# A change to a kernel

A Trainium2 kernel in raw Bass. Each change is traced through the code before it is run; then its result is given, and at the end why.

## The inputs

From the reference program:

~~~python
kernel_name = 'mk_decoder_preln_d1_seqx_r4_8a4c88'
~~~

The reference program's inputs, by name, type and shape:

~~~text
x: float32 [4, 1024, 256]
ctx_1024: float32 [4, 154, 256]
L0_attn_W_in: float32 [256, 1024]
L0_attn_conv_w: float32 [512, 4]
L0_attn_conv_b: float32 [512]
L0_attn_W_x: float32 [512, 32]
L0_attn_W_dt: float32 [512, 512]
L0_attn_b_dt: float32 [512]
L0_attn_A_log: float32 [512, 16]
L0_attn_D: float32 [512]
L0_attn_W_out: float32 [512, 256]
L0_xattn_hW: float32 [256, 256]
L0_xattn_hb: float32 [256]
L0_xattn_cW: float32 [256, 256]
L0_xattn_cb: float32 [256]
L0_xattn_qW: float32 [256, 256]
L0_xattn_qb: float32 [256]
L0_xattn_kW: float32 [256, 256]
L0_xattn_kb: float32 [256]
L0_xattn_vW: float32 [256, 256]
L0_xattn_vb: float32 [256]
L0_xattn_oW: float32 [256, 256]
L0_xattn_ob: float32 [256]
L0_ffn_norm_weight: float32 [256]
L0_ffn_gate_weight: bfloat16 [8, 256]
L0_ffn_gate_bias: bfloat16 [8]
L0_ffn_mlp1_weight: bfloat16 [8, 512, 256]
L0_ffn_mlp1_bias: bfloat16 [8, 512]
L0_ffn_mlp2_weight: bfloat16 [8, 256, 256]
L0_ffn_mlp2_bias: bfloat16 [8, 256]
~~~

## The kernel

This version passes the check below. Parts that the changes do not touch are left out, as marked.

~~~python
from contextlib import ExitStack
import concourse.bass as bass
from concourse import mybir
F32 = mybir.dt.float32
BF16 = mybir.dt.bfloat16
U32 = mybir.dt.uint32
ACT = mybir.ActivationFunctionType
ALU = mybir.AluOpType
AX_X = mybir.AxisListType.X
P = 128
HALF = 512
EPS = 1e-5
LIMIT = 7.0
ALPHA = 1.702
STEP_CAP = 30.0
def decoder_layer(nc, t, out):
    B, S, D = t["x"].shape
    DI = t["W_dt"].shape[0]
    N = t["A_log"].shape[1]
# ... lines 20 to 22 left out
    I = t["mlp2_wT"].shape[1]
    LK = t["ctxT"].shape[1] // B
    DK, CT, TT = D // P, DI // P, S // P
    NH = S // HALF
    TH = TT // NH
    KEYS = LK // 2
    ALLK = B * LK
    assert NH == 2 and DK == 2 and I == 2 * P and LK % 2 == 0 and KEYS <= P and E * NH == N
    bd = nc.dram_tensor("b_rows", (B * N, S), F32, kind="Internal").ap()
# ... lines 32 to 39 left out
    with ExitStack() as ctx:
# ... lines 41 to 49 left out
        chan = sb("chan", [P, 3, CT])
        a_neg = sb("a_neg", [P, CT * N])
# ... lines 52 to 70 left out
        nfT = sb("nfT", [P, DK, S], BF16)
        xc = sb("xc", [P, CT, S])
        dt = sb("dt", [P, CT, S])
        dtu = sb("dtu", [P, CT, S])
# ... lines 75 to 93 left out
        def slot(par, d):
            return slots[par * CT + d]
# ... lines 96 to 100 left out
        b_bcs = [b_bc[:, :, :].rearrange("p c t -> p (c t)"), w_out[:, :, :].rearrange("p k n -> p (k n)")]
        xp = dtu[:, :, :].rearrange("p a s -> p (a s)")[:, 0:2 * (PAD + S)].rearrange("p (r s) -> p r s", r=2)
        soft = work[:, 0:CT * NH * HALF].rearrange("p (r t) -> p r t", r=CT * NH)
# ... lines 104 to 131 left out
        def part(n):
            o[0] += n
            return work[:, o[0] - n:o[0]]
# ... lines 135 to 148 left out
        kq_all = part(DK * ALLK).rearrange("p (b k f) -> p b k f", b=B, k=DK)
        k_row = part(ALLK)[0:1, :]
        vo_all = dt[:, :, :].rearrange("p a s -> p (a s)")[0:KEYS, E * D:E * D + 2 * B * D]
        assert o[0] <= NORM_AT
        w2_raw = dt[:, :, :].rearrange("p a d -> p (a d)")[:, 0:E * D].bitcast(BF16)
        ps = ctx.enter_context(nc.psum_tensor("ps", [P, 8, HALF], F32))
        HT_BANKS = 2
# ... lines 156 to 163 stand in the diff
        w_fold = sem("w_fold")
        w_late = sem("w_late")
        passed = sem("passed")
# ... lines 167 to 181 left out
        b_stored = sem("b_stored")
        comb_stored = sem("comb_stored")
        b_loaded = [sem("b_loaded0"), sem("b_loaded1")]
# ... lines 185 to 193 left out
        act_freed = sem("act_freed")
# ... lines 195 to 201 left out
        dtu_ready = [sem("dtu_ready_first"), sem("dtu_ready_last")]
        exp_ready = sem("exp_ready")
        dbu_ready = sem("dbu_ready")
        scan_done = sem("scan_done")
        hT_ready = sem("hT_ready")
# ... lines 207 to 211 left out
        both_neg = sem("both_neg")
        both_linear = sem("both_linear")
        both_clipped = sem("both_clipped")
        both_u = sem("both_u")
# ... lines 216 to 237 left out
        gap_exp = sem("gap_exp")
        comb_ready = sem("comb_ready")
        mix_added = sem("mix_added")
# ... lines 241 to 249 stand in the diff
            return [(kind, k, c) for k in range(CT if kind in ("Z", "Y") else DK)]
# ... lines 251 to 270 stand in the diff
                self.jobs = [j for j in (all_jobs if with_a else alone_jobs)
                             if (with_a if j[0] in kinds_a else with_c)]
                self.banks = [late_banks.get(j, i % 8) for i, j in enumerate(self.jobs)]
# ... lines 274 to 277 left out
            def bank(self, job):
                return ps[:, self.banks[self.jobs.index(job)], :]
            def wait_mm(self, eng, job):
                eng.wait_ge(mm_ready, self.before[0] + self.jobs.index(job) + 1)
            def wait_taken(self, eng, job):
                by_dve = job in self.taken[1]
                eng.wait_ge(dve_freed if by_dve else act_freed,
                            self.before[1 + by_dve] + self.taken[by_dve].index(job) + 1)
# ... lines 286 to 296 left out
        def phase_between(b):
            if isinstance(b, int) and b == 0:
                return Phase(None, 0, False, True, [0, 0, 0])
            before = [n + (b - 1) * m for n, m in zip(total_a, total_both)]
            if isinstance(b, int):
                return Phase(b - 1, None, True, False, before)
            return Phase(b - 1, b, True, True, before)
        def wait_apart(eng, sem, value):
            eng.wait_ge(sem, value)
            eng.sem_inc(passed, 1)
# ... lines 307 to 313 left out
        KCH = ALLK // 2
# ... lines 315 to 318 left out
        def state(b, hf, it, par):
            return b * N + hf * (N // 2) + it * 2 + par
        ITS = N // 4
        DBU_CREDIT, SCAN_CREDIT, HT_CREDIT, HT_READY_CREDIT = 8, 4, HT_BANKS, 16
# ... lines 323 to 342 left out
        def _(sp):
# ... lines 344 to 365 left out
            sp.dma_start(gate_b[:, :, :], t["gate_b"].partition_broadcast(P)).then_inc(w_late, 16)
            sp.dma_start(norm_w[:, :], t["norm_w"].partition_broadcast(P)).then_inc(w_late, 16)
# ... lines 368 to 370 left out
            sp.dma_start(kqd.rearrange("(b p) (k f) -> p b k f", p=P, k=DK), kq_all).then_inc(fold_stored, 16)
            sp.dma_start(vod.rearrange("(b p) f -> p b f", p=KEYS),
                         vo_all.rearrange("p (b f) -> p b f", b=B)).then_inc(fold_stored, 16)
# ... lines 374 to 379 stand in the diff
                    wait_apart(sp, dbu_ready, (r + 1) * (N * CT) + DBU_CREDIT)
                    wait_apart(sp, hT_ready, (r + 1) * (N * TT) + HT_READY_CREDIT)
                    sp.dma_start(w_out[:, :, :].rearrange("p k n -> p (k n)"), w_outd).then_inc(w_out_loaded, 16)
# ... lines 383 to 385 left out
                if r is not None and b is not None:
                    ph.wait_mm(sp, ("Y", CT - 1, NH - 1))
                    sp.sem_inc(passed, 1)
                    load_x(b, xn_a, x_in)
                if r is not None:
                    ph.wait_taken(sp, ("V", TT - 1, 0))
                    sp.dma_start(x2d[bass.ds(r * S, S), :].rearrange("(a p) d -> p a d", p=P),
                                 xt[:, :, :]).then_inc(x2_stored, 16)
                if b is not None:
                    sp.dma_start(kq[:, :, :], kqd[bass.ds(b * P, P), :].rearrange("p (k f) -> p k f", k=DK)
                                 ).then_inc(kv_loaded, 16)
                    sp.dma_start(vo[:, :, :], vod[bass.ds(b * KEYS, KEYS), :].rearrange("p (k f) -> p k f", k=2)
                                 ).then_inc(kv_loaded, 16)
                    sp.dma_start(rows[0:1, 0:LK], k_rowd[bass.ds(b, 1), :]).then_inc(kv_loaded, 16)
                    ph.wait_taken(sp, ("B", 0, NH - 1))
# ... lines 401 to 411 stand in the diff
                    sp.dma_start(res[:, :, :],
                                 x2d[bass.ds(bp * S + hf * HALF, HALF), :].rearrange("(a p) d -> p a d", p=P)
                                 ).then_inc(res_loaded, 16)
                def store_out(hf):
                    wait_apart(sp, out_ready, bp * 2 + hf + 1)
                    sp.dma_start(out_rows[bass.ds(bp * S + hf * HALF, HALF), :].rearrange("(a p) d -> p a d", p=P),
# ... lines 418 to 438 stand in the diff
                loads(1, 2, ITS - 1)
                if bp is not None:
                    load_res(1)
                loads(1, ITS - 1, ITS)
# ... lines 443 to 446 left out
            sp.wait_ge(out_stored, B * 2 * 16 + STORE_CREDIT)
        @block.gpsimd
        def _(pool):
# ... lines 450 to 464 left out
            def norm_scale(n, row, c):
                tiles = slice(c * TH, (c + 1) * TH)
# ... lines 467 to 469 left out
            def phases(ph):
                r, b = ph.c_row, ph.a_row
                if r is not None:
                    for c in halves:
                        for d in range(CT // 2):
                            ph.wait_taken(pool, ("Y", d, c))
                            cols = slice(c * HALF, (c + 1) * HALF)
# ... lines 477 to 482 left out
                if r is not None:
                    for c in halves:
                        norm_scale(1, r, c)
                if b is not None:
                    ph.wait_mm(pool, ("T2" if r is not None else "T", DK - 1, NH - 1))
                    pool.sem_inc(passed, 1)
                    pool.memset(stage[:, :, :], 0.0).then_inc(y_zeroed, 1)
                if r is not None:
                    for n in (2, 3):
# ... lines 492 to 503 stand in the diff
                    pool.wait_ge(wbc_loaded[1 - par], (bp * 2 * ITS + hf * ITS + it) * 16 + 16 * par)
                    pool.wait_ge(both_a, state(bp, hf, it, par) * 2 + HALF_CREDIT)
                    pool.tensor_tensor(ex_a, ex_a, wbc[:, 1 - par:2 - par, :].broadcast_to([P, 2, HALF]),
                                       ALU.mult).then_inc(aw_ready, 1)
                def add_evicted(hf, it, par):
                    for e in range(EVICTED):
                        pool.wait_ge(evict_ready, (state(b, hf, it, par) - 1) * EVICTED + e + 1)
# ... lines 511 to 530 stand in the diff
                turns(pool, body)
                if bp is not None:
                    weigh(1, ITS, 0)
                add_evicted(1, ITS, 0)
            over_rows(pool, phases, loop)
        @block.scalar
        def _(act):
# ... lines 538 to 555 left out
            def keep_folded(first, last_one):
                act.wait_ge(w_fold, (FOLD_LOADS + 1) * 16)
                for i in range(first, min(last_one, len(fold_jobs))):
# ... lines 559 to 562 left out
                    if what == "WQH":
                        act.activation(wqh[:, k, :], bank[:, 0:D], ACT.Copy)
                        last = act.activation(bq[:, k, :], bank[:, D:D + 1], ACT.Identity, bias=fbias[:, 0, k:k + 1])
                    elif what in "ckv":
                        dst = {"c": cT, "k": kT, "v": vT}[what]
                        last = act.activation(dst[:, k, keys], bank[:, 0:KCH], ACT.Identity,
                                              bias=fbias[:, 1 + "ckv".index(what), k:k + 1])
                    elif what == "KQ":
                        last = act.activation(kq_all[:, c * (B // 2):(c + 1) * (B // 2), k, :],
                                              bank[:, 0:KCH].rearrange("p (b f) -> p b f", b=B // 2), ACT.Copy)
                    elif what == "KROW":
                        last = act.activation(k_row[:, keys], bank[0:1, 0:KCH], ACT.Copy)
                    elif what == "WQO":
                        last = act.activation(w_qo[:, k, :], bank[:, 0:D], ACT.Copy)
                    elif what == "OROW":
                        last = act.activation(o_row[0:1, :], bank[0:1, 0:D], ACT.Copy)
                    else:
                        last = act.activation(vo_all[:, k * D:(k + 1) * D], bank[0:KEYS, 0:D], ACT.Copy)
                    last.then_inc(fold_kept, 1)
            def phases(ph):
                r, b = ph.c_row, ph.a_row
                def conv_in(d):
                    for c in halves:
                        ph.wait_mm(act, ("X", d, c))
                        act.activation(xp[:, d % 2, PAD + c * HALF:PAD + (c + 1) * HALF],
                                       ph.bank(("X", d, c)), ACT.Copy).then_inc(act_freed, 1)
# ... lines 589 to 602 stand in the diff
                        act.activation(dst[:, job[1], c * HALF:(c + 1) * HALF], ph.bank(job), ACT.Copy
                                       ).then_inc(act_freed, 1)
                def score_exps(c):
                    act.wait_ge(negm_ready, r * NH + c + 1)
                    for job in tiles_of("Q", c):
                        a = job[1]
                        act.activation(probs[:, a, :], ph.bank(job)[:, 0:LK], ACT.Exp,
                                       scale=float(D) ** -0.5, bias=negm[:, a:a + 1], accum_out=rsum[:, a:a + 1]
                                       ).then_inc(act_freed, 1)
# ... lines 612 to 641 left out
                if b is not None:
# ... lines 643 to 650 left out
                    for c in halves:
                        ph.wait_mm(act, ("B", 0, c))
                        act.activation(bc_sb[:, c * HALF:(c + 1) * HALF], ph.bank(("B", 0, c))[0:2 * N, :], ACT.Copy
                                       ).then_inc(act_freed, 1)
                if r is not None:
                    for a in range(TT):
                        act.wait_ge(x16_ready, r * TT + a + 1)
# ... lines 658 to 704 stand in the diff
                    wait_apart(act, evict_added, w * EVICTED + EVICTED)
                    for e in range(EVICTED):
                        wait_apart(act, hT_ready, w * TT + (e + 1 + HT_READY_CREDIT))
                        act.activation(evicted[:, e, :], ps[:, e % HT_BANKS, :], ACT.Copy,
                                       scale=c_tok[:, e, bass.ds(n, 1)]).then_inc(evict_ready, 1)
                def gate_chain(hf, it, par, j):
                    s = state(bp, hf, it, par)
# ... lines 712 to 716 left out
                    def tanh_neg():
# ... lines 718 to 721 left out
                        act.activation(bank, bank, ACT.Identity, bias=shift[:, 0:1]).then_inc(both_neg, 1)
                    return relu, tanh_neg
                def linear_in(hf, it, par, j):
                    bank = ps[:, LINEAR_BANK, :]
                    wait_apart(act, p1_ready, state(bp, hf, it, par) * 4 + (j * 2 + 2))
                    act.activation(bank, bank, ACT.Relu, scale=-1.0,
                                   bias=bias1[:, bass.ds(it * 8 + (par * 4 + 2 + j), 1)]).then_inc(both_linear, 1)
                def clip(n):
                    bank = ps[:, LINEAR_BANK, :]
# ... lines 731 to 755 stand in the diff
                def expert_only(hf, it, par):
                    ex_g, ex_t, ex_l, _ = ex_sets[par]
                    s = state(bp, hf, it, par)
                    n = state(0, hf, it, par)
                    col = it * 8 + par * 4
                    for j in range(2):
# ... lines 762 to 764 left out
                        act.activation(ex_g[:, j, :], ps[:, GATE_BANK, :], ACT.Relu, scale=-1.0,
                                       bias=bias1[:, bass.ds(col + j, 1)]).then_inc(g_ready, 1)
# ... lines 767 to 786 left out
        def _(dve):
# ... lines 788 to 802 left out
            def norm_stats(ph, n, src, c):
                kind, row = ("a", ph.a_row) if n == 0 else ("c", ph.c_row)
                tiles = range(c * TH, (c + 1) * TH)
# ... lines 806 to 820 left out
            def phases(ph):
                r, b = ph.c_row, ph.a_row
                def convolve(d):
# ... lines 824 to 828 left out
                    dve.tensor_scalar(v, xp[:, d % 2, 0:S], conv_w[:, d, 0:1], chan[:, 0, d:d + 1],
                                      ALU.mult, ALU.add).then_inc(conv_done, 1)
                    for k in range(1, KTAPS):
                        dve.wait_ge(conv_done, base + k)
                        dve.scalar_tensor_tensor(v, xp[:, d % 2, k:k + S], conv_w[:, d, k:k + 1], v,
                                                 ALU.mult, ALU.add).then_inc(conv_done, 1)
                def silu(d):
                    dve.wait_ge(tanh_done, b * CT + d + 1)
                    dve.scalar_tensor_tensor(xc[:, d, :], tanh[:, d % 2, :], 1.0, xc[:, d, :],
# ... lines 838 to 844 stand in the diff
                    dve.wait_ge(soft_ready, b * CT * NH + i + 1)
                    dve.scalar_tensor_tensor(dt[:, d, c * HALF:(c + 1) * HALF], ph.bank(steps[i]),
                                             chan[:, 1, d:d + 1], soft[:, i, :],
                                             ALU.add, ALU.max).then_inc(dve_freed, 1)
                def add_to_stream(kind, c):
                    for job in tiles_of(kind, c):
# ... lines 851 to 854 left out
                    ph.wait_taken(dve, tiles_of(kind, c)[-1])
                def score_max(c):
                    tiles = slice(c * TH, (c + 1) * TH)
# ... lines 858 to 863 left out
                def mean_square(c):
                    tiles = slice(c * TH, (c + 1) * TH)
# ... lines 866 to 873 left out
                if r is not None:
                    for c in halves:
                        cols = slice(c * HALF, (c + 1) * HALF)
# ... lines 877 to 915 left out
                if r is not None:
                    for c in halves if b is not None else (1,):
                        score_max(c)
                    for c in halves:
                        tiles = slice(c * TH, (c + 1) * TH)
# ... lines 921 to 938 left out
                if b is not None:
# ... lines 940 to 947 left out
                    ph.wait_mm(dve, ("C", 0, 0))
                    dve.tensor_copy(c_tok[:, :, :],
                                    ph.bank(("C", 0, 0)).rearrange("p (a n) -> p a n", n=2 * N)[:, 0:TT, N:2 * N]
                                    ).then_inc(dve_freed, 1)
                if r is not None:
                    mean_square(1)
# ... lines 954 to 977 stand in the diff
                dve.tensor_tensor(lg16[:, :, :], ph.bank(("G", 0, 0))[:, 0:TT * E].rearrange("p (a e) -> p a e", e=E),
                                  gate_b[:, :, :].broadcast_to([P, TT, E]), ALU.add).then_inc(dve_freed, 1)
                ph.wait_taken(dve, ("G", 0, 0))
# ... lines 981 to 1003 left out
            def loop(b, bp):
                def accumulate(hf, it, par, a):
                    w = state(b, hf, it, par) - 1
                    n = it * 2 + (hf * (N // 2) + par - 1)
                    dve.wait_ge(hT_ready, w * TT + (a + 1 + HT_READY_CREDIT))
                    dve.scalar_tensor_tensor(stage[:, a, :], ps[:, a % HT_BANKS, :], c_tok[:, a, bass.ds(n, 1)],
                                             stage[:, a, :], ALU.mult, ALU.add).then_inc(hT_used, 1)
                def finalize(hf, part):
# ... lines 1012 to 1014 left out
                    if part == 0:
                        dve.wait_ge(p2_ready, state(bp, hf, ITS - 1, 1) + 1 + EX_CREDIT)
# ... lines 1017 to 1020 left out
                    elif part == 2:
                        dve.wait_ge(mix_taken, bp * 2 + hf + 2)
                        dve.tensor_tensor(mix[:, :], mix[:, :], flat16, ALU.add).then_inc(mix_added, 1)
                    elif part == 3:
                        dve.wait_ge(mix_added, bp * 2 + hf + 1)
                        dve.tensor_tensor(flat[:, first_half], mix[:, first_half], flat[:, first_half], ALU.add)
# ... lines 1027 to 1041 stand in the diff
                    wait_apart(dve, both_clipped, s * 2 + j + 1)
                    wait_apart(dve, both_u, s * 2 + j + 1 + HALF_CREDIT)
                    if j == 0:
                        wait_apart(dve, p2_ready, s - 1 + EX_CREDIT)
                    dve.scalar_tensor_tensor(gated_a[par][:, j, :], ps[:, LINEAR_BANK, :], 1.0 - LIMIT,
# ... lines 1047 to 1084 stand in the diff
                    second = hf == 1 and isinstance(it, int) and par == 1
                    s = state(bp, hf, it, par)
                    n = state(0, hf, it, par)
# ... lines 1088 to 1123 left out
        def _(pe):
            pe.sem_inc(p2_ready, EX_CREDIT)
            pe.sem_inc(hT_ready, HT_READY_CREDIT)
            def fold(ph):
                pe.wait_ge(w_fold, (FOLD_LOADS + 1) * 16)
                pe.wait_ge(consts, 6)
                for i, (what, k, c) in enumerate(fold_jobs):
                    bank = ps[:, (FOLD_BANK + i) % 8, :]
                    cols = slice(k * P, (k + 1) * P)
# ... lines 1133 to 1159 left out
            def transposes(ph, job, src, idn):
                _, k, c = job
# ... lines 1162 to 1166 left out
            def phases(ph):
                r, b = ph.c_row, ph.a_row
                if r is None:
                    pe.wait_ge(consts, 6)
                for job in ph.jobs:
# ... lines 1172 to 1180 stand in the diff
                if c == 0 and d < HT_BANKS:
                    pe.wait_ge(hT_used, r * (N * SUMMED) + (N * SUMMED - HT_BANKS + d + 1 + HT_CREDIT))
                product(ph.bank(job), [(w_in[:, k, DI + d * P:DI + (d + 1) * P], xnT[:, k, c * HALF:(c + 1) * HALF])
                                       for k in range(DK)]).then_inc(mm_ready, 1)
            def job_y(ph, r, b, job):
                if job == ("Y", 0, 0):
                    pe.wait_ge(evict_added, r * (N * EVICTED) + (N * EVICTED + EVICTED))
# ... lines 1188 to 1203 left out
            def job_x(ph, r, b, job):
                _, d, c = job
# ... lines 1206 to 1223 left out
            def job_pt(ph, r, b, job):
                _, k, c = job
# ... lines 1226 to 1266 left out
            def job_n(ph, r, b, job):
                _, k, c = job
# ... lines 1269 to 1304 left out
            def loop(b, bp):
                if bp is not None:
                    pe.wait_ge(dve_scaled, 5)
                def transpose_states(w, par, tiles):
                    pe.wait_ge(scan_done, w * CT + CT + SCAN_CREDIT)
                    for a in tiles:
                        if EVICTED <= a < 2 * EVICTED:
                            pe.wait_ge(evict_ready, w * EVICTED + (a - EVICTED + 1))
                        else:
                            pe.wait_ge(hT_used, w * SUMMED + (a + 1 if a < EVICTED else a - EVICTED + 1))
                        for d in range(CT):
                            mm = pe.transpose(ps[:, a % HT_BANKS, d * P:(d + 1) * P],
                                              slot(par, d)[:, a * P:(a + 1) * P], ident[:, :])
                        mm.then_inc(hT_ready, 1)
                def bias_product(hf):
                    pe.wait_ge(mix_taken, bp * 2 + hf + 1)
                    if b is None and hf == 0:
                        phase_between(B).wait_taken(pe, ("CT", 0, NH - 1))
                    for a in range(TH):
                        tok = slice((hf * TH + a) * P, (hf * TH + a + 1) * P)
                        pe.matmul(ps[:, 6 + a // 2, (a % 2) * D:(a % 2 + 1) * D], rows[32:32 + E, tok],
                                  bias2[32:32 + E, :], start=(a % 2 == 0), stop=True, skip_group_check=True)
# ... lines 1327 to 1338 left out
                def down(hf, it, par, tiles):
                    s = state(bp, hf, it, par)
                    if not isinstance(it, int) or par >= lag:
                        down_products(s - lag, (par - lag) % 2, it * (4 * D) + (par - lag) * 2 * D, tiles)
                    elif hf == 1:
                        down_products(s - lag, (par - lag) % 2, (E + par - lag) * 2 * D, tiles)
                def up(hf, it, par, j, g):
                    taken = both_a if g else both_u
                    pe.wait_ge(taken, state(bp, hf, it, par) * 2 + (j + HALF_CREDIT))
# ... lines 1348 to 1364 stand in the diff
                        if hf == 1 and isinstance(it, int) and par == 1:
                            bias_product(hf)
                        down(hf, it, par, (0,))
                        up(hf, it, par, 1, 1)
                        down(hf, it, par, (1,))
                def expert_only(hf, it, par, first):
                    if not (hf == 0 and first):
# ... lines 1372 to 1418 left out
~~~

## The check

Each version is built for the chip and then run in the instruction-level simulator with its race detector on. The run must end, and the outputs must be finite and agree with the reference within bounds. A version can fail by a data race, a semaphore race, a deadlock, NaN or inf, wrong values, a read of memory that it has not written, or a refusal by the build. The simulator fills memory that was never written with NaN and refuses most reads of bytes that still belong to an earlier tile.

## Change 1, to the kernel above

~~~diff
--- before.py
+++ after.py
@@ -156,8 +156,11 @@
         GATE_BANK, LINEAR_BANK = 4, 5
         EVICTED = 2
         SUMMED = TT - EVICTED
-        def decay_in(d, alone):
-            bank = HT_BANKS + (d % 2) * 2 if alone else HT_BANKS
+        def decay_in(d, alone, opening=False):
+            if opening:
+                bank = (2, 4, 2, 0)[d]
+            else:
+                bank = HT_BANKS + (d % 2) * 2 if alone else HT_BANKS
             return ps[:, bank:bank + 2, :].rearrange("p a t -> p (a t)")
         w_first = sem("w_first")
         w_early = sem("w_early")
@@ -241,9 +244,8 @@
         halves = range(NH)
         def x_jobs(tiles):
             return [("X", d, c) for d in tiles for c in halves]
-        steps = [("S", d, c) for c in halves for d in range(CT)]
-        BATCH = CT * NH - 3
-        assert BATCH == CT + 1
+        steps = [("S", d, c) for d in range(CT) for c in halves]
+        LAST_STEP = CT * NH - 1
         def tiles_of(kind, c):
             if kind in ("O", "Q", "V"):
                 return [(kind, c * TH + a, 0) for a in range(TH)]
@@ -251,20 +253,21 @@
         def both(kind):
             return tiles_of(kind, 0) + tiles_of(kind, 1)
         head = [job for c in halves for kind in ("Z", "Y") for job in tiles_of(kind, c)] + both("O")
-        tail = ([("B", 0, c) for c in halves] + [("C", 0, 0)] + steps[0:2] + both("N") + steps[2:3] +
-                [("G", 0, 0)] + steps[3:5] + [("CT", 0, c) for c in halves] + steps[5:])
+        tail = ([("B", 0, c) for c in halves] + [("C", 0, 0)] + steps[0:2] + tiles_of("N", 0) + steps[2:3] +
+                tiles_of("N", 1) + steps[3:4] + [("G", 0, 0)] + steps[4:6] + [("CT", 0, c) for c in halves] + steps[6:])
         all_jobs = (head + both("T") + x_jobs((0, 1)) + both("T2") + x_jobs((2, 3)) + both("Q") + both("PT") +
                     both("V") + tail)
         alone_jobs = (head + [job for c in halves for kind in ("T2", "Q") for job in tiles_of(kind, c)] +
                       [job for c in halves for kind in ("PT", "V") for job in tiles_of(kind, c)] + tail)
-        late_banks = {**{job: i for i, job in enumerate(steps[0:6])}, steps[6]: 7, steps[7]: 6,
-                      **{("N", k, c): 6 + k for c in halves for k in range(DK)}, ("G", 0, 0): 6, ("CT", 0, 0): 7, ("CT", 0, 1): 6}
+        late_banks = {**dict(zip(steps, (2, 3, 4, 5, 6, 7, 0, 1))),
+                      **{("N", k, c): (6, 0)[c] + k for c in halves for k in range(DK)}, ("G", 0, 0): 0,
+                      ("CT", 0, 0): 0, ("CT", 0, 1): 1}
         kinds_a = ("T", "X", "B", "C", "S")
         act_late = both("PT") + [("B", 0, c) for c in halves] + both("N") + [("CT", 0, c) for c in halves]
         act_order = both("T") + x_jobs((0, 1)) + both("T2") + x_jobs((2, 3)) + both("Q") + act_late
         act_alone = [job for c in halves for kind in ("T2", "Q") for job in tiles_of(kind, c)] + act_late
         dve_order = ([job for c in halves for kind in ("Z", "Y") for job in tiles_of(kind, c)] + both("O") +
-                     both("V") + [("C", 0, 0), ("G", 0, 0)] + steps)
+                     both("V") + [("C", 0, 0)] + steps[0:2] + [("G", 0, 0)] + steps[2:])
         class Phase:
             def __init__(self, c_row, a_row, with_c, with_a, before):
                 self.c_row, self.a_row, self.before = c_row, a_row, before
@@ -374,6 +377,11 @@
             sp.dma_start(k_rowd.rearrange("b (o f) -> o b f", o=1), k_row.rearrange("o (b f) -> o b f", b=B)
                          ).then_inc(fold_stored, 16)
             sp.wait_ge(fold_stored, 3 * 16)
+            def load_b(b, hf, it, par):
+                wait_apart(sp, dbu_ready, state(b, hf, it, par) * CT + CT)
+                sp.dma_start(b_bcs[par].rearrange("p (o t) -> p o t", o=1),
+                             bd[bass.ds(state(b, hf, it, par), 1), :].partition_broadcast(P)
+                             ).then_inc(b_loaded[par], 16)
             def phases(ph):
                 r, b = ph.c_row, ph.a_row
                 if r is not None:
@@ -401,11 +409,14 @@
                     sp.dma_start(bd[bass.ds(b * N, N), :], bc_sb[0:N, :]).then_inc(b_stored, 16)
                 if r is not None:
                     wait_apart(sp, x2_stored, r * 16 + 16)
+                if b is not None:
+                    wait_apart(sp, b_stored, b * 16 + 16)
+                    for par in range(2):
+                        load_b(b, 0, 0, par)
+                if r is not None:
                     ph.wait_taken(sp, ("CT", 0, NH - 1))
                     sp.dma_start(combd[bass.ds(r * E, E), :], rows[32:32 + E, :]).then_inc(comb_stored, 16)
                     wait_apart(sp, comb_stored, r * 16 + 16)
-                if b is not None:
-                    wait_apart(sp, b_stored, b * 16 + 16)
             def loop(b, bp):
                 def load_res(hf):
                     wait_apart(sp, out_stored, (bp * 2 + hf) * 16 + STORE_CREDIT)
@@ -418,21 +429,19 @@
                                  res[:, :, :]).then_inc(out_stored, 16)
                 if bp is not None:
                     load_res(0)
-                def loads(hf, first, last):
+                def loads(hf, first, last, opening=False):
                     with sp.Fori(first, last) as it:
                         for par in range(2):
-                            if b is not None:
-                                wait_apart(sp, dbu_ready, state(b, hf, it, par) * CT + CT)
-                                sp.dma_start(b_bcs[par].rearrange("p (o t) -> p o t", o=1),
-                                             bd[bass.ds(state(b, hf, it, par), 1), :].partition_broadcast(P)
-                                             ).then_inc(b_loaded[par], 16)
+                            if b is not None and not opening:
+                                load_b(b, hf, it, par)
                             if bp is not None:
                                 wait_apart(sp, aw_ready, state(bp, hf, it, par) - 1 + EX_CREDIT)
                                 sp.dma_start(wbc[:, par:par + 1, :],
                                              combd[bass.ds(bp * E + it * 2 + par, 1),
                                                    hf * HALF:(hf + 1) * HALF].partition_broadcast(P)
                                              ).then_inc(wbc_loaded[par], 16)
-                loads(0, 0, ITS)
+                loads(0, 0, 1, True)
+                loads(0, 1, ITS)
                 loads(1, 0, 2)
                 if bp is not None:
                     store_out(0)
@@ -492,12 +501,22 @@
                         for c in halves:
                             norm_scale(n, r, c)
                 if b is not None:
-                    for job in steps[0:BATCH]:
+                    pool.wait_ge(b_loaded[0], b * (2 * ITS) * 16 + 16)
+                    for i, job in enumerate(steps):
                         _, d, c = job
-                        ph.wait_taken(pool, job)
                         cols = slice(c * HALF, (c + 1) * HALF)
-                        pool.tensor_tensor(dtu[:, d, cols], dt[:, d, cols], xc[:, d, cols],
-                                           ALU.mult).then_inc(dtu_ready[0], 1)
+                        if i < LAST_STEP:
+                            ph.wait_taken(pool, job)
+                            pool.tensor_tensor(dtu[:, d, cols], dt[:, d, cols], xc[:, d, cols],
+                                               ALU.mult).then_inc(dtu_ready[0], 1)
+                        if c == NH - 1:
+                            pool.wait_ge(dtu_ready[0], b * LAST_STEP + min(i + 1, LAST_STEP))
+                            if i == LAST_STEP:
+                                pool.wait_ge(dtu_ready[1], b + 1)
+                            state_product(b * N, 0, d)
+            def state_product(w, par, d):
+                pool.wait_ge(hT_ready, (w - 1) * TT + HT_READY_CREDIT)
+                pool.tensor_tensor(slot(par, d), dtu[:, d, :], b_bcs[par], ALU.mult).then_inc(dbu_ready, 1)
             def loop(b, bp):
                 def weigh(hf, it, par):
                     ex_a = gated_a[1 - par]
@@ -511,20 +530,15 @@
                         pool.tensor_tensor(stage[:, e, :], stage[:, e, :], evicted[:, e, :],
                                            ALU.add).then_inc(evict_added, 1)
                 def body(hf, it, par, first):
+                    if hf == 0 and first:
+                        return
                     w = state(b, hf, it, par)
                     pool.wait_ge(b_loaded[par], (b * 2 * ITS + hf * ITS + it) * 16 + 16)
-                    if hf == 0 and first:
-                        pool.wait_ge(dtu_ready[0], b * BATCH + BATCH)
                     for d in range(CT):
-                        if d >= 1 and hf == 0 and first:
-                            pool.wait_ge(dtu_ready[1], b * (CT * NH - BATCH) + d)
-                        pool.wait_ge(hT_ready, (w - 1) * TT + HT_READY_CREDIT)
-                        pool.tensor_tensor(slot(par, d), dtu[:, d, :], b_bcs[par], ALU.mult
-                                           ).then_inc(dbu_ready, 1)
-                    if not (hf == 0 and first):
-                        add_evicted(hf, it, par)
-                        if bp is not None:
-                            weigh(hf, it, par)
+                        state_product(w, par, d)
+                    add_evicted(hf, it, par)
+                    if bp is not None:
+                        weigh(hf, it, par)
                 if b is None:
                     return
                 pool.wait_ge(y_zeroed, b + 1)
@@ -589,14 +603,25 @@
                 def silu_tanh(d):
                     act.wait_ge(conv_done, b * CT * KTAPS + (d + 1) * KTAPS)
                     act.activation(tanh[:, d % 2, :], xc[:, d, :], ACT.Tanh).then_inc(tanh_done, 1)
-                def soft_exps(batch):
+                def soft_exps(*batch):
                     for i in batch:
                         act.wait_ge(cap_ready, b * CT * NH + i + 1)
                         act.activation(soft[:, i, :], soft[:, i, :], ACT.Exp).then_inc(soft_exp, 1)
-                def soft_logs(batch):
+                def soft_logs(*batch):
+                    act.preload_act_table(ACT.Ln)
                     for i in batch:
                         act.wait_ge(soft_exp, b * CT * NH + i + 1)
                         act.activation(soft[:, i, :], soft[:, i, :], ACT.Ln, bias=1.0).then_inc(soft_ready, 1)
+                    act.preload_act_table(ACT.Exp)
+                def opening_decay(d):
+                    ph.wait_taken(act, steps[d * NH + NH - 1])
+                    decay(b, r is None, 0, 0, 0, d, opening=r is not None)
+                def experts_in(c):
+                    for _, k, _ in tiles_of("N", c):
+                        ph.wait_mm(act, ("N", k, c))
+                        act.activation(nfT[:, k, c * HALF:(c + 1) * HALF],
+                                       ph.bank(("N", k, c)).bitcast(BF16)[:, 0:HALF], ACT.Copy
+                                       ).then_inc(act_freed, 1)
                 def keep_normed(kind, dst, c):
                     for job in tiles_of(kind, c):
                         ph.wait_mm(act, job)
@@ -658,47 +683,54 @@
                         act.activation(square[:, a, :], xc16[:, a, :], ACT.Square, accum_out=ssq[:, a:a + 1]
                                        ).then_inc(ssq_ready, 1)
                 if b is not None:
-                    soft_exps(range(2))
-                if r is not None:
-                    for _, k, c in both("N"):
-                        ph.wait_mm(act, ("N", k, c))
-                        act.activation(nfT[:, k, c * HALF:(c + 1) * HALF],
-                                       ph.bank(("N", k, c)).bitcast(BF16)[:, 0:HALF], ACT.Copy
-                                       ).then_inc(act_freed, 1)
-                if b is not None:
-                    soft_exps(range(2, 3))
+                    soft_exps(0, 1)
+                    soft_logs(0, 1)
+                if r is not None:
+                    experts_in(0)
+                if b is not None:
+                    opening_decay(0)
+                    soft_exps(2)
+                if r is not None:
+                    experts_in(1)
+                if b is not None:
+                    soft_exps(3)
+                    soft_logs(2, 3)
                 if r is not None:
                     act.wait_ge(gap_ready, r + 1)
                     act.activation(tw[:, 1, :], tw[:, 0, :], ACT.Exp).then_inc(gap_exp, 1)
                 if b is not None:
-                    soft_exps(range(3, 5))
+                    soft_exps(4)
                 if r is not None:
                     for c in halves:
                         ph.wait_mm(act, ("CT", 0, c))
                         act.activation(rows[32:32 + E, c * HALF:(c + 1) * HALF], ph.bank(("CT", 0, c))[0:E, :],
                                        ACT.Copy).then_inc(act_freed, 1)
                 if b is not None:
-                    soft_exps(range(5, BATCH))
-                    soft_logs(range(BATCH))
-                    soft_exps(range(BATCH, CT * NH))
-                    soft_logs(range(BATCH, CT * NH))
+                    opening_decay(1)
+                    soft_exps(5)
+                    soft_logs(4, 5)
+                    soft_exps(6)
+                    opening_decay(2)
+                    soft_exps(7)
+                    soft_logs(6, 7)
+                    opening_decay(3)
                 if b is None:
                     ph.wait_all_taken(act)
                 else:
-                    ph.wait_taken(act, steps[BATCH])
                     if r is not None:
                         wait_apart(act, x2_stored, b * 16)
                         wait_apart(act, x16_ready, b * TT)
                         wait_apart(act, b_stored, b * 16 + 16)
+            def decay(b, alone, hf, it, par, d, opening=False, back=1):
+                wait_apart(act, scan_done, state(b, hf, it, par) * CT + (d + 1 - (2 if alone or opening else back))
+                           + SCAN_CREDIT)
+                act.activation(decay_in(d, alone, opening), dt[:, d, :], ACT.Exp,
+                               scale=a_neg[:, bass.ds(it * 2 + (d * N + hf * (N // 2) + par), 1)]
+                               ).then_inc(exp_ready, 1)
             def loop(b, bp):
                 if bp is not None:
                     act.wait_ge(shift_set, 3)
                     act.wait_ge(dve_scaled, 5)
-                def decay(hf, it, par, d):
-                    wait_apart(act, scan_done, state(b, hf, it, par) * CT + d - (bp is None) + SCAN_CREDIT)
-                    act.activation(decay_in(d, bp is None), dt[:, d, :], ACT.Exp,
-                                   scale=a_neg[:, bass.ds(it * 2 + (d * N + hf * (N // 2) + par), 1)]
-                                   ).then_inc(exp_ready, 1)
                 def evict(hf, it, par):
                     w = state(b, hf, it, par) - 1
                     n = it * 2 + (hf * (N // 2) + par - 1)
@@ -731,25 +763,35 @@
                     wait_apart(act, both_linear, n)
                     act.activation(bank, bank, ACT.Relu, scale=-1.0, bias=shift[:, 2:3]).then_inc(both_clipped, 1)
                 def body(hf, it, par, first):
-                    running = not (hf == 0 and first)
                     if bp is not None:
                         s = state(bp, hf, it, par)
                         chains = [gate_chain(hf, it, par, j) for j in range(2)]
-                    decay(hf, it, par, 0)
-                    if running:
-                        evict(hf, it, par)
+                    if hf == 0 and first:
                         if bp is not None:
-                            clip(s * 2)
-                    decay(hf, it, par, 1)
+                            for part in chains[0]:
+                                part()
+                            decay(b, False, 0, 0, 1, 0, back=2)
+                            linear_in(hf, it, par, 0)
+                            clip(s * 2 + 1)
+                            for part in chains[1]:
+                                part()
+                            linear_in(hf, it, par, 1)
+                        return
+                    if bp is None or not (hf == 0 and isinstance(it, int) and it == 0):
+                        decay(b, bp is None, hf, it, par, 0)
+                    evict(hf, it, par)
+                    if bp is not None:
+                        clip(s * 2)
+                    decay(b, bp is None, hf, it, par, 1)
                     if bp is not None:
                         for part in chains[0]:
                             part()
-                    decay(hf, it, par, 2)
+                    decay(b, bp is None, hf, it, par, 2)
                     if bp is not None:
                         linear_in(hf, it, par, 0)
                         clip(s * 2 + 1)
                         chains[1][0]()
-                    decay(hf, it, par, 3)
+                    decay(b, bp is None, hf, it, par, 3)
                     if bp is not None:
                         chains[1][1]()
                         linear_in(hf, it, par, 1)
@@ -838,7 +880,8 @@
                                              ALU.add, ALU.mult).then_inc(xc_ready, 1)
                 def cap(i):
                     ph.wait_mm(dve, steps[i])
-                    dve.tensor_scalar(soft[:, i, :], ph.bank(steps[i]), chan[:, 1, i % CT:i % CT + 1], STEP_CAP,
+                    d = steps[i][1]
+                    dve.tensor_scalar(soft[:, i, :], ph.bank(steps[i]), chan[:, 1, d:d + 1], STEP_CAP,
                                       ALU.add, ALU.min).then_inc(cap_ready, 1)
                 def step(i):
                     _, d, c = steps[i]
@@ -954,24 +997,46 @@
                     for c in halves:
                         expert_input(c)
                 if b is not None:
-                    for i in range(3):
+                    alone = r is None
+                    def opening_scan(d):
+                        scan(b * N, 0, d, decay_in(d, alone, not alone))
+                    for i in (0, 1):
                         cap(i)
+                    for i in (0, 1):
+                        step(i)
+                    for i in (2, 3):
+                        cap(i)
+                    if alone:
+                        opening_scan(0)
                 if r is not None:
                     route(ph)
                 if b is not None:
-                    for i in range(3, BATCH):
+                    cap(4)
+                    for i in (2, 3):
+                        step(i)
+                    cap(5)
+                    opening_scan(1 if alone else 0)
+                    for i in (4, 5):
+                        step(i)
+                    for i in (6, 7):
                         cap(i)
-                    for i in range(CT * NH):
-                        if BATCH <= i + 2 < CT * NH:
-                            cap(i + 2)
+                    if not alone:
+                        opening_scan(1)
+                    for i in (6, 7):
                         step(i)
-                        if i >= BATCH:
-                            _, d, c = steps[i]
-                            cols = slice(c * HALF, (c + 1) * HALF)
-                            ph.wait_taken(dve, steps[i])
-                            dve.tensor_tensor(dtu[:, d, cols], dt[:, d, cols], xc[:, d, cols], ALU.mult
-                                              ).then_inc(dtu_ready[1], 1)
+                    _, d, c = steps[LAST_STEP]
+                    cols = slice(c * HALF, (c + 1) * HALF)
+                    ph.wait_taken(dve, steps[LAST_STEP])
+                    dve.tensor_tensor(dtu[:, d, cols], dt[:, d, cols], xc[:, d, cols], ALU.mult
+                                      ).then_inc(dtu_ready[1], 1)
+                    for d in (2, 3):
+                        opening_scan(d)
                     wait_apart(dve, y_zeroed, b + 1)
+            def scan(w, par, d, decays):
+                dve.wait_ge(exp_ready, w * CT + d + 1)
+                dve.wait_ge(dbu_ready, w * CT + d + 1 + DBU_CREDIT)
+                h = slot(par, d)
+                dve.tensor_tensor_scan(h, decays, h, 0.0, ALU.mult, ALU.add).then_inc(scan_done, 1)
             def route(ph):
                 r = ph.c_row
                 ph.wait_mm(dve, ("G", 0, 0))
@@ -1027,15 +1092,8 @@
                     else:
                         dve.tensor_tensor(flat[:, last_half], mix[:, last_half], flat[:, last_half], ALU.add
                                           ).then_inc(out_ready, 1)
-                def scan(hf, it, par, d):
-                    w = state(b, hf, it, par)
-                    dve.wait_ge(exp_ready, w * CT + d + 1)
-                    dve.wait_ge(dbu_ready, w * CT + d + 1 + DBU_CREDIT)
-                    h = slot(par, d)
-                    dve.tensor_tensor_scan(h, decay_in(d, bp is None), h, 0.0,
-                                           ALU.mult, ALU.add).then_inc(scan_done, 1)
-                def gate_product(hf, it, par, j):
-                    wait_apart(dve, both_neg, state(bp, hf, it, par) * 2 + j + 1)
+                def gate_product(s, j):
+                    wait_apart(dve, both_neg, s * 2 + j + 1)
                     dve.scalar_tensor_tensor(gate_t[:, j, :], gate_t[:, j, :], 1.0, ps[:, GATE_BANK, :],
                                              ALU.add, ALU.mult).then_inc(both_u, 1)
                 def linear_product(s, par, j):
@@ -1047,38 +1105,42 @@
                                              gate_t[:, j, :], ALU.add, ALU.mult).then_inc(both_a, 1)
                 def body(hf, it, par, first):
                     second = hf == 1 and isinstance(it, int) and par == 1
-                    running = not (hf == 0 and first)
+                    after = hf == 0 and isinstance(it, int) and it == 0
+                    w = state(b, hf, it, par)
                     if bp is not None:
                         s = state(bp, hf, it, par)
-                    scan(hf, it, par, 0)
-                    if running:
-                        accumulate(hf, it, par, 2)
-                        accumulate(hf, it, par, 3)
+                    if hf == 0 and first:
                         if bp is not None:
-                            linear_product(s - 1, 1 - par, 1)
+                            gate_product(s, 0)
+                            linear_product(s, par, 0)
+                        return
+                    scan(w, par, 0, decay_in(0, bp is None))
+                    accumulate(hf, it, par, 2)
+                    accumulate(hf, it, par, 3)
+                    if bp is not None:
+                        if after:
+                            gate_product(s - 1, 1)
+                        linear_product(s - 1, 1 - par, 1)
                     if bp is not None and second:
                         finalize(0, 0)
                         finalize(0, 1)
-                    scan(hf, it, par, 1)
-                    if running:
-                        accumulate(hf, it, par, 4)
-                        accumulate(hf, it, par, 5)
+                    scan(w, par, 1, decay_in(1, bp is None))
+                    accumulate(hf, it, par, 4)
+                    accumulate(hf, it, par, 5)
                     if bp is not None:
-                        gate_product(hf, it, par, 0)
+                        gate_product(s, 0)
                         if second:
                             finalize(0, 2)
-                    scan(hf, it, par, 2)
-                    if running:
-                        accumulate(hf, it, par, 6)
+                    scan(w, par, 2, decay_in(2, bp is None))
+                    accumulate(hf, it, par, 6)
                     if bp is not None:
                         linear_product(s, par, 0)
                         if second:
                             finalize(0, 3)
-                    scan(hf, it, par, 3)
-                    if running:
-                        accumulate(hf, it, par, 7)
+                    scan(w, par, 3, decay_in(3, bp is None))
+                    accumulate(hf, it, par, 7)
                     if bp is not None:
-                        gate_product(hf, it, par, 1)
+                        gate_product(s, 1)
                         if second:
                             finalize(0, 4)
                 def expert_only(hf, it, par, first):
@@ -1172,9 +1234,6 @@
                     {"Z": job_z, "Y": job_y, "O": job_o, "T": job_t, "X": job_x, "T2": job_t2, "Q": job_q,
                      "PT": job_pt, "V": job_v, "B": job_b, "C": job_c, "S": job_s, "N": job_n, "G": job_g,
                      "CT": job_ct}[job[0]](ph, r, b, job)
-                if b is not None:
-                    ph.wait_taken(pe, ("B", 0, NH - 1) if r is None else ("CT", 0, NH - 1))
-                    ph.wait_taken(pe, steps[5])
             def job_z(ph, r, b, job):
                 _, d, c = job
                 ph.wait_bank(pe, job)
@@ -1348,17 +1407,29 @@
                     up_product(hf, it, par, j, g)
                 def body(hf, it, par, first):
                     def transposes_of(tiles):
-                        if not (hf == 0 and first):
-                            transpose_states(state(b, hf, it, par) - 1, 1 - par, tiles)
+                        transpose_states(state(b, hf, it, par) - 1, 1 - par, tiles)
+                    if hf == 0 and first:
+                        if bp is not None:
+                            phase_between(b).wait_taken(pe, steps[3])
+                            up(hf, it, par, 0, 0)
+                            up(hf, it, par, 0, 1)
+                            phase_between(b).wait_taken(pe, ("CT", 0, NH - 1))
+                            phase_between(b).wait_taken(pe, steps[5])
+                            bias_product(hf)
+                        return
                     transposes_of((0, 1))
                     if bp is not None:
-                        up(hf, it, par, 0, 0)
-                        if hf == 0 and first:
-                            phase_between(b).wait_taken(pe, steps[-1])
-                            bias_product(hf)
-                    transposes_of((2, 3, 4, 5))
-                    if bp is not None:
+                        if hf == 0 and isinstance(it, int):
+                            up(0, 0, 0, 1, 0)
+                            up(0, 0, 0, 1, 1)
+                            transposes_of((2, 3, 4, 5))
+                            up(hf, it, par, 0, 0)
+                        else:
+                            up(hf, it, par, 0, 0)
+                            transposes_of((2, 3, 4, 5))
                         up(hf, it, par, 0, 1)
+                    else:
+                        transposes_of((2, 3, 4, 5))
                     transposes_of((6, 7))
                     if bp is not None:
                         up(hf, it, par, 1, 0)
~~~

### Trace

1. Hunks in order.
- `decay_in` gains `opening`, with start banks (2,4,2,0), two banks each.
- `steps` becomes d-major; `LAST_STEP` = 7. `tail`, `late_banks` and `dve_order` are reordered.
- SP: `load_b` is factored out, and the first two B rows load inside the phase.
- Pool: `state_product` for state 0 moves into the phase, and the first loop body is empty.
- ACT: exps and logs go in pairs, and `opening_decay(d)` moves into the phase. The loop's first body runs only the expert chains, plus an early decay.
- DVE: `opening_scan(d)` moves into the phase, and the first body runs `gate_product` and `linear_product`.
- PE: the end-of-phase waits on CT and `steps[5]` are removed. The first body waits on `steps[3]`, does two ups, then waits on CT and `steps[5]` before the bias.

2. Bank table with CT=4, NH=2. Steps 0..7 are (0,0),(0,1),(1,0),(1,1),(2,0),(2,1),(3,0),(3,1), in banks 2,3,4,5,6,7,0,1. N c=0 uses 6,7; N c=1 uses 0,1; G uses 0; CT uses 0,1. The opening decays use d0: 2-3, d1: 4-5, d2: 2-3, d3: 0-1. The constants are `GATE_BANK` 4 and `LINEAR_BANK` 5. `wait_bank` is left out, so reuse inside the phase rests on it.

3. Does `dve_order` match DVE's issue? With r and b both present, the takes are C, step(0), step(1), then `route` taking G, then steps 2,3,4,5,6,7. The list is `[C] + steps[0:2] + [G] + steps[2:]`. They agree. Alone, G filters out, and the order still agrees.

4. Channel index: `cap` now uses `d = steps[i][1]`, and `step` unpacks d. With d-major steps, i=1 is d=0 and c=1, so both use channel 0. Correct.

5. Pool counts. `dtu_ready[0]` gets 7 per row (i 0..6) and `dtu_ready[1]` gets one. At i=1 the wait is b*7+2; at i=3, b*7+4; at i=5, b*7+6; at i=7, b*7+7 plus `dtu_ready[1] >= b+1`. Each product follows both halves of its own d. These wait on the completion count, so the cross-core problem on GpSimd stays away.

6. SP: can the early B load run too soon? For w = b*N, `dbu_ready >= w*4+4` with credit 8 needs 4(w-1) real products. For par 1 it needs 4w, so all earlier states are finished. `b_bcs[1]` is `w_out`. With r present this load follows the wait for ("V",TT-1,0), and PE issued O well before V. The bd row is protected by `b_stored`. The per-row load count stays at `ITS` per parity and half, because `opening=True` skips only the load already made. The aliases behind `slots` are left out and are not judged.

7. Could the phase deadlock with r and b present?
- ACT `opening_decay(0)` waits for step(1), which needs only logs 0 and 1.
- DVE `route` needs `gap_exp`, which follows `soft_logs(2, 3)`; those need only caps 2 and 3, issued before `route`.
- ACT `soft_exps(4)` needs cap(4), after `route`.
- `opening_scan(0)` needs decay 0 and Pool product 0; both exist by then.
- ACT `opening_decay(2)` waits `scan_done >= w*4+1+credit`, which is scan 0, and `steps[5]` taken, after scan 0. `soft_exps(6)` needs cap(6), also there.
- `opening_decay(3)` needs scan 1 and step 7; DVE issues both before scan 3. Decay 2 reuses banks 2-3 only after scan 0.
No cycle appears.

8. Row 0 alone: opening is False, so decays use 2-3, 4-5, 2-3, 4-5. Decay 2 waits for scan 0 and decay 3 for scan 1. Steps 0..3 are taken before banks 2..5 are overwritten, by the `wait_taken` in `opening_decay`. No expert products run, since bp is None.

9. Loop handshakes when bp exists. PE `up(0,0)` and `up(0,1)` feed ACT chain 0 and `linear_in` 0. DVE then issues `gate_product(s, 0)` and `linear_product(s, par, 0)`. ACT chain 1 needs PE's `up(0,0,0,1,0)`, after transposes 0 and 1, which need all four scans of state 0, already issued. `up(0,0,0,1,1)` needs `both_a` from the first linear product, whose clip `clip(s * 2 + 1)` is in the first body. `accumulate` 2 and 3 need transposes 2 and 3, after those ups and after ACT's evict. `gate_product(s - 1, 1)` precedes PE's next `up(hf, it, par, 0, 0)`. Progress holds. The early decay with `back=2` waits `scan_done` = w*4-1 (w = state 1), three scans of state 0, so scan 2 has left banks 2-3.

10. Who else touches banks 4-5 around the first body? With r present, `opening_decay(1)` has ACT write `ps[:, 4:6, :]`, and DVE `opening_scan(1)` reads it. On DVE the order is step(2), step(3), cap(5), scan 0, steps 4 and 5, cap(6), cap(7), then `opening_scan(1)`. PE, once its job for step 7 is issued, enters the loop: `dve_scaled >= 5`, then `phase_between(b).wait_taken(pe, steps[3])`, then `up(hf, it, par, 0, 0)`. Does `steps[3]` cover scan 1? No: step(3) is DVE's last read of bank 5 for the step product, and precedes both ACT's decay 1 and DVE's scan 1.

11. Does the wait within `up` cover it? For b=1, bp=0, s=0: `both_u >= 0 + HALF_CREDIT`, the credit only. For `up(...,0,1)`, `both_a >= 0 + HALF_CREDIT`, likewise. For a later row the wait asks for products of the previous row's experts, finished before this phase. Neither counter moves with decay 1 or scan 1. `scan_done` is first awaited by PE in `transpose_states`, after both ups. The waits for CT and `steps[5]` also come after both ups, and even they precede scan 1 on DVE. `up_product` is left out; the printed call follows its bank waits, and nothing printed gives it a scan wait.

12. Does data dependence order them indirectly? `opening_scan(1)` follows cap(7), which waits for PE's step 7 matmul. So the scan is held until after step 7, while PE goes from step 7 straight to the gate matmul in bank 4. The order runs opposite to what is needed. Cap(6) and cap(7) take DVE time first, so the PE write can precede or overlap the scan. Bank 5 has the same exposure from the linear up. ACT's write of decay 1 is also unordered with these ups. The Trainium skill's PSUM page says a TensorE write and a VectorE or ScalarE access in one bank and quadrant at once is a collision, not arbitrated. A matmul landing first would also replace the decays that scan 1 needs.

13. Other nearby sites: `bias_product` writes banks 6 and 7 after `steps[5]` is taken, and no opening decay uses those. Transposes into banks 0-1 wait for all of state 0's scans, scan 3 among them. Only banks 4-5 lack an order.

14. Weighing: counts and progress hold. The expected fault is a PE write to banks 4 and 5 against ACT's opening decay 1 and DVE's opening scan 1, from the first combined row onward, with no semaphore between them. The race detector should report it before wrong values are compared. The one reservation is a wait hidden in `up_product`, `job_s` or `over_rows`.

Verdict before the run: it fails with a data race (chance of passing: 14 in 100).

### Result

The version failed with a data race.

~~~text
PsumBankConflict: PSUM bank conflict (core 0): PE WRITE(ps) and the earlier Activation WRITE(ps) both use PSUM bank 4, partitions 0-31, and nothing orders them: the earlier instruction is Activation instruction #247 and engine PE is only synchronized with Activation instructions through #246.
Prior Instruction I-2281 : ACT Activation out=[dt.float32@ps_set+2048:[[4096, 128], [1, 1024]]] in=[dt.float32@dt_set+1024:[[4096, 128], [1, 1024]], 0, dt.float32@a_neg_set+16:[[64, 128], [1, 1]], 0] func=ActivationFunctionType.Exp  update:S[exp_ready]++1
Current Instruction I-7705 :  PE Matmult wait:S[both_u]>=R[PE_tmp_7702] out=[dt.float32@ps_set+2048:[[4096, 128], [1, 512]]] in=[dt.bfloat16@nfT_set:[[2048, 128], [1, 512]], dt.bfloat16@w1_set:[[8192, 128], [1, 128]]] start_tensor_calc=True stop_tensor_calc=False tile_size=(128, 128) tile_position=(0, 0) 
~~~

## Trying a fix

Steps 10 to 12 found this: Activation #247 is `opening_decay(1)`, writing from bank 4; I-7705 is the gate matmul after `both_u`. A repair needs PE to wait for state 0's scan 1, ordering decay and scan before both `up` calls. Other printed bank reuses hold.

~~~diff
--- before.py
+++ after.py
@@ -1412,4 +1412,5 @@
                         if bp is not None:
                             phase_between(b).wait_taken(pe, steps[3])
+                            pe.wait_ge(scan_done, state(b, hf, it, par) * CT + 2 + SCAN_CREDIT)
                             up(hf, it, par, 0, 0)
                             up(hf, it, par, 0, 1)
~~~

Scan 1 waits for decay 1 through `exp_ready`, so the count of two scans plus `SCAN_CREDIT` orders PE after both users of banks 4 and 5. Scan 1 needs no PE work issued after the phase, so no cycle appears. The remaining risk is a second fault, hidden so far, in the left-out `slots` aliases or `wait_bank`, or in the reordered expert handshakes; the printed counts favour a pass. Chance of passing: 76 in 100.

The patched version passed the check.

The run confirms that the wait for scan 1 closes the reported conflict; the patched version was not run on a chip. The patch cures the fault and keeps the change, giving up the overlap of the first two `up` calls with the opening decay 1 and scan 1. The waits on `steps[3]` and `steps[5]` are now redundant, since DVE takes both before scan 1. "Other printed bank reuses hold" rests inside the phase on the left-out `wait_bank`.

## Why change 1 failed

The message and the Trainium skill's PSUM page give the rule: accesses by two engines to one bank and quadrant must be ordered. Before the change a combined row's decays stayed in banks 2 and 3 (`else HT_BANKS`), and only an alone row's decays used 4 and 5. On a chip a collision raises an error and loses data, and a matmul landing between decay and scan destroys the decays.

The trace in hindsight. Step 10 found the site, and steps 11 and 12 closed off the other orderings. The message names only the ACT write; the exposure of scan 1 and of bank 5 follows from the printed code. The failure settles the reservation in step 14: no left-out wait ordered this pair. The patched version passes with one wait added, which agrees with step 13 that only banks 4 and 5 lacked an order, and with the progress found in steps 7 and 9. Step 2 left reuse inside the phase to the unprinted `wait_bank`; the passing run reported no conflict there.

To carry over. When work that fills PSUM is moved ahead of a loop into other banks, check that the next user of each bank is ordered, directly or through other waits, after the last access to the new contents, not only after the event that allowed them to be written.
